# A change to a kernel

A Trainium2 kernel in raw Bass. Each change is traced through the code before it is run; then its result is given, and at the end why.

## The inputs

From the reference program:

~~~python
kernel_name = 'mk_adaln_d2_jaxref_r8_0219d5'
~~~

The reference program's inputs, by name, type and shape:

~~~text
L0_attn_x: float32 [8, 512, 128]
L0_attn_norm1_g: float32 [128]
L0_attn_norm1_b: float32 [128]
L0_attn_qkv_w: float32 [384, 128]
L0_attn_proj_w: float32 [128, 128]
L0_attn_proj_b: float32 [128]
L0_attn_norm2_g: float32 [128]
L0_attn_norm2_b: float32 [128]
L0_attn_fc1_w: float32 [512, 128]
L0_attn_fc1_b: float32 [512]
L0_attn_fc2_w: float32 [128, 512]
L0_attn_fc2_b: float32 [128]
L0_ffn_Wg: float32 [8, 128, 512]
L0_ffn_Wu: float32 [8, 128, 512]
L0_ffn_Wd: float32 [8, 512, 128]
L0_c: float32 [8, 128]
L0_wmod: float32 [128, 768]
L1_attn_Wqkv: float32 [128, 384]
L1_attn_Wout: float32 [128, 128]
L1_attn_head_scales: float32 [8]
L1_attn_head_dirs: float32 [8, 3]
L1_ffn_Wq: float32 [16, 64, 128]
L1_ffn_Wk: float32 [16, 64, 128]
L1_ffn_Wv: float32 [8, 64, 128]
L1_ffn_Ws: float32 [16, 8, 128]
L1_ffn_Wd: float32 [16, 8, 128]
L1_ffn_Wo: float32 [8, 128, 64]
L1_c: float32 [8, 128]
L1_wmod: float32 [128, 768]
~~~

## The kernel

This version passes the check below. Parts that the changes do not touch are left out, as marked.

~~~python
from contextlib import ExitStack
import concourse.bass as bass
from concourse import mybir
F32 = mybir.dt.float32
F32R = mybir.dt.float32r
BF16 = mybir.dt.bfloat16
ALU = mybir.AluOpType
ACT = mybir.ActivationFunctionType
X_AXIS = mybir.AxisListType.X
P = 128
NB = 8
T = 512
NT = T // P
H0, D0 = 16, 8
NJ = 4
NE = 8
H1, D1 = 8, 16
HS, DS = 16, 64
NP = HS // 2
VW = DS + 1
NQ = 8
GROUP = 4
NG = HS // GROUP
QUERIES_AT = (8, 11)
PIECES_AT = 5
PIECES_BY = 2
MIXED_AT = 20
NPROD = 3
EPS_LN, EPS_ATTN = 1e-5, 1e-6
BIG = 3.0e38
MASKED = -1.0e30
SA0, CA0, GA0, SB0, CB0, GB0, SA1, CA1, GA1, SB1, CB1, GB1 = range(12)
LNS = 6
N1, N2 = NT * H1, NT * HS
A1 = 5
E1 = A1 + N1 + 3
MARKS = {"load": 1, "attn0": 24, "moe_in": 3, "experts": NE * NJ + 2, "attn1": E1 + 6, "gates": 13,
         "values": NQ * NT + 1}
PER = {}
VALUES_V = [n for n in range(NQ * NT) if n % 3 == 2]
OUTPUTS_V = [n for n in range(NQ * NT) if n // NQ == NT - 1 and n % 2]
def by_pool(n, by_v):
    return n - by_vector(n, by_v)
def by_vector(n, by_v):
    return sum(m < n for m in by_v)
def head_steps():
    steps = [("queries", 0), ("queries", 1)]
    for m in range(N2):
        i, h = m // HS, m % HS
        if i < NT - 1 and h in QUERIES_AT:
            steps.append(("queries", 2 * (i + 1) + QUERIES_AT.index(h)))
        if m >= HS + MIXED_AT and (m - MIXED_AT) % HS == 0:
# ... lines 53 to 55 left out
        steps.append(("head", m))
    last = len(steps) - 1
    steps += [("rest", 0)] * 4 + [("mixed", NT - 2), ("rest", 0), ("result", NT - 2)] + [("rest", 0)] * 6
    steps += [("mixed", NT - 1), ("rest", 0), ("result", NT - 1)]
    at = {step: k for k, step in enumerate(steps)}
    pieces = {}
    for n in range(NQ * NT):
        i, q = n // NQ, n % NQ
        m = (i + 1) * HS + PIECES_AT + PIECES_BY * q
        if i == NT - 1:
            k = last + 6 + q
        else:
            k = at["head", m] if m < N2 else last + m - N2 + 1
        pieces[k] = n
    return steps, pieces, last + 1
HEAD_STEPS, PIECE_AT, FINISH_AT = head_steps()
PIECE_STEP = {n: k for k, n in PIECE_AT.items()}
TURN = [sum(kind != "rest" for kind, _ in HEAD_STEPS[:k + 1]) for k in range(len(HEAD_STEPS))]
NTURNS = TURN[-1]
MARKS["heads"] = FINISH_AT
MARKS["finish"] = len(HEAD_STEPS) + 1 - FINISH_AT
def step_of(k):
    return (*HEAD_STEPS[k], TURN[k]) if 0 <= k < len(HEAD_STEPS) else ("rest", 0, 0)
def build(nc, a, row_table, out):
    ctx = ExitStack()
    with ctx:
        def sb(name, shape, dt=F32):
            return ctx.enter_context(nc.sbuf_tensor(name, shape, dt))
        def sem(name, per=0):
            s = ctx.enter_context(nc.semaphore(name))
            PER[name] = per
            return s, per
        ident = sb("ident", [P, P])
        ident_bf = sb("ident_bf", [P, P], BF16)
        causal_bf = sb("causal_bf", [P, P], BF16)
        block8 = sb("block8", [P, P])
# ... lines 92 to 98 left out
        fc1T = sb("fc1T", [P, T])
        fc2T = sb("fc2T", [P, NJ, P])
        proj_b_row = sb("proj_b_row", [1, NT, P])
        cols = sb("cols", [P, 9])
        Wg = sb("Wg", [P, 2, T])
        Wu = sb("Wu", [P, 2, T])
        Wd = sb("Wd", [P, 2, NJ, P])
        W1 = sb("W1", [P, 3 * P])
        Wout = sb("Wout", [P, P])
# ... lines 108 to 110 left out
        gatesT = sb("gatesT", [P, 2 * P])
        WoT = sb("WoT", [P, NJ, P])
        mod = sb("mod", [P, NB, 12])
        rows0 = sb("rows0", [P, 3, P])
        rows1a = sb("rows1a", [P, P])
        rows1b = sb("rows1b", [P, P])
        HQ = HS // NQ
# ... lines 118 to 129 left out
        def part(at, shape):
            n = 1
            for x in shape:
                n *= x
            names = "abcd"[:len(shape)]
            v = arena[:, at:at + n]
            return v if len(shape) == 1 else v.rearrange(f"p ({' '.join(names)}) -> p {' '.join(names)}", **dict(zip(names, shape)))
        h0m = part(0, [NT, P])
        h0 = sb("h0", [P, NT, P])
# ... lines 139 to 153 left out
        xg = xin
        hid = part(3584, [NJ, T])
        yS = nrm.rearrange("p i c -> p (i c)")
        x3 = h0
# ... lines 158 to 196 left out
        ym = sb("ym", [P, NE * DS])
        ymT = sb("ymT", [P, NJ, P])
        resc = sb("resc", [P, P])
        resg = sb("resg", [P, P])
        xout = sb("xout", [P, NT, P])
        bank = [ctx.enter_context(nc.psum_tensor(f"bank{i}", [P, T], F32)) for i in range(8)]
        F0, F1, F2, F3, S0, S1, TB, OB = bank
        def tiles(t):
            return t[:, :].rearrange("p (i c) -> p i c", i=NT)
        def wait(eng, s, b, k):
            number, offset = b
            k += offset * s[1]
            if not (isinstance(number, int) and number * s[1] + k == 0):
                eng.wait_ge(s[0], number * s[1] + k)
# ... lines 211 to 360 left out
        NTURN = len(turns)
# ... lines 362 to 367 left out
                def advance(gen, m):
                    while gen[1] < m:
                        gen[1] = next(gen[0], 10 ** 6)
# ... lines 371 to 384 left out
        FRONT_A = ("load", "attn0", "moe_in")
        FRONT_B = ("attn1", "gates")
        def program(eng, stages):
            def of(names, b, offset=0):
                return [(name, (b, offset)) for name in names]
            schedule(stages, [(of(FRONT_A, 0), []), (of(("experts",), 0), []),
                              (of(FRONT_B, 0), []), (of(FRONT_A, 1) + of(("experts",), 1), of(("values",), 0))])
            second = eng.alloc_register("second")
            with eng.Fori(1, NB - 1) as b:
                schedule(stages, [(of(("heads",), b, -1), of(FRONT_B, b) + of(FRONT_A, b, 1))])
                eng.reg_mov(second, b)
                c = eng.snap(second, min_val=1, max_val=NB - 2)
                schedule(stages, [(of(("experts",), c, 1), of(("finish",), c, -1) + of(("values",), c))])
            last = NB - 1
            schedule(stages, [(of(("heads",), last - 1), of(FRONT_B, last)),
                              (of(("finish",), last - 1) + of(("values",), last), []),
                              (of(("heads",), last), []), (of(("finish",), last), [])])
        def value_piece(n):
            i, q = n // NQ, n % NQ
            return (prod[:, n % NPROD, :].rearrange("p (h d e) -> p h d e", h=HQ, e=NE),
                    pv[:, i % 2, :].rearrange("p (e d) -> p d e", e=NE).unsqueeze(1).to_broadcast([P, HQ, DS, NE]),
                    mixv[:, i, HQ * q:HQ * q + HQ, :].unsqueeze(2).to_broadcast([P, HQ, DS, NE]))
        def output_piece(n):
            i, q = n // NQ, n % NQ
            return (prod[:, n % NPROD, :].rearrange("p (d h) -> p d h", h=HS),
                    oa[:, i % 2, :, 0:DS].rearrange("p h d -> p d h"),
                    coef[:, i % 2, :, q].unsqueeze(1).to_broadcast([P, DS, HS]))
        @block.sync
        def _(sp):
# ... lines 414 to 442 left out
            def expert(b, e):
                wait(sp, down_ps, b, NJ * (e - 1) if e >= 2 else 0)
                sp.dma_start(Wg[:, e % 2, :], a["L0_ffn_Wg"][e, :, :]).then_inc(experts_in[e % 2][0], 16)
                sp.dma_start(Wu[:, e % 2, :], a["L0_ffn_Wu"][e, :, :]).then_inc(experts_in[e % 2][0], 16)
                sp.dma_start(Wd[:, e % 2, :, :], a["L0_ffn_Wd"][e, :, :].rearrange("(j p) c -> p j c", p=P)).then_inc(experts_in[e % 2][0], 16)
            def experts(b):
                for e in range(2, NE):
                    yield NJ * (e - 1) + 2
                    expert(b, e)
                yield MARKS["experts"]
            def load(b):
                wait(sp, x3_r, b, 0)
                sp.dma_start(xin[:, :, :], a["L0_attn_x"][bass.ds(b[0] + b[1], 1), :, :].rearrange("o (i p) c -> p (o i) c", p=P)).then_inc(x_in[0], 16)
                sp.dma_start(rows0[:, :, :].rearrange("p m c -> p (m c)"), row_table[bass.ds(b[0] + b[1], 1), 0:3 * P].to_broadcast([P, 3 * P])).then_inc(x_in[0], 16)
                wait(sp, WoutG_r, b, 0)
                sp.dma_start(rows1a[:, :], row_table[bass.ds(b[0] + b[1], 1), 3 * P:4 * P].to_broadcast([P, P])).then_inc(rows1a_in[0], 16)
                expert(b, 0)
                expert(b, 1)
                yield 1
            def values(b):
                wait(sp, xout_r, b, 0)
                sp.dma_start(rows1b[:, :], row_table[bass.ds(b[0] + b[1], 1), 4 * P:5 * P].to_broadcast([P, P])).then_inc(rows1b_in[0], 16)
                yield MARKS["values"]
            def finish(b):
                yield MARKS["finish"] - 1
                wait(sp, xout_r, b, NT)
                sp.dma_start(out[bass.ds(b[0] + b[1], 1), :, :].rearrange("o (i p) c -> p (o i) c", p=P), xout[:, :, :]).then_inc(stored[0], 16)
                yield MARKS["finish"]
            program(sp, {"load": load, "experts": experts, "values": values, "finish": finish})
            sp.wait_ge(stored[0], 16 * NB)
        @block.gpsimd
        def _(g):
# ... lines 475 to 492 left out
            def cut(tile, n, size, inner, k):
                view = tile.rearrange("p (n s) -> p n s", n=n)
                g.affine_select(out=view, in_=view, compare_op=ALU.is_ge, fill=0.0, base=0,
                                pattern=[[-size, n], [0, inner]], channel_multiplier=1).then_inc(const_g[0], 1)
                g.wait_ge(const_g[0], k)
                g.affine_select(out=view, in_=view, compare_op=ALU.is_ge, fill=0.0, base=size - 1,
                                pattern=[[size, n], [0, inner]], channel_multiplier=-1).then_inc(const_g[0], 1)
# ... lines 500 to 506 left out
            def rstd_of(b, n):
                wait(g, ln_eps, b, n + 1)
                g.tensor_tensor(rstd[:, :], vareps[:, :], minus_half[:, :], ALU.pow).then_inc(ln_rstd[0], 1)
            def attn0(b):
                rstd_of(b, 0)
                yield 1
                rstd_of(b, 1)
                yield 14
                rstd_of(b, 2)
                wait(g, x2_r, b, 1)
                g.tensor_tensor(x2g, x2[:, :, :], rows0[:, 2:3, :].to_broadcast([P, NT, P]), ALU.mult).then_inc(x2g_r[0], 1)
                wait(g, x2g_r, b, 1)
                wait(g, x_in, b, 32)
                g.tensor_tensor(xg[:, :, :], x2g, xin[:, :, :], ALU.add).then_inc(xg_r[0], 1)
                yield 24
            def moe_in(b):
                rstd_of(b, 3)
                yield 3
            def attn1(b):
                rstd_of(b, 4)
                yield 4
                wait(g, rows1a_in, b, 16)
                wait(g, out1_ps, b, 0)
                g.tensor_tensor(WoutG[:, :], Wout[:, :], rows1a[:, :], ALU.mult).then_inc(WoutG_r[0], 1)
                yield E1 + 2
                rstd_of(b, 5)
                yield MARKS["attn1"]
            def gates(b):
                yield 2
                for r in range(2):
                    wait(g, topk_v, b, 2 + 5 * r)
                    g.tensor_tensor(cand, eq, first_wins[:, :].unsqueeze(1).to_broadcast([P, 2 * NT * HS, NE]), ALU.mult).then_inc(topk_g[0], 1)
                    yield (8, 11)[r]
                wait(g, sig_v, b, 2)
                wait(g, topk_v, b, 9)
                half = NT * HS
# ... lines 543 to 550 left out
                g.tensor_tensor(mixf, w1, w2, ALU.add).then_inc(mix_g[0], 1)
                yield MARKS["gates"]
            def values(b):
                wait(g, mix_g, b, 3)
                wait(g, ym_r, b, 0)
                for n in range(NQ * NT):
                    if n not in VALUES_V:
                        wait(g, pv_r, b, n // NQ + 1)
                        if n >= NPROD:
                            wait(g, vals_r, b, n - NPROD + 1)
                        g.tensor_tensor(*value_piece(n), ALU.mult).then_inc(vprod_r[0], 1)
                    yield n + 1
            def heads(b):
                wait(g, vals_r, b, NQ * NT)
                wait(g, maskB_r, b, 1)
                yield from mixing(b, 0, FINISH_AT)
            def finish(b):
                yield from mixing(b, FINISH_AT, len(HEAD_STEPS) + 1)
            def mixing(b, first, end):
                for i in range(NT):
                    if not first <= PIECE_STEP[NQ * (i + 1) - 1]:
                        continue
                    if first <= PIECE_STEP[NQ * i] < end:
                        yield max(PIECE_STEP[NQ * i] - 2 - first, 0)
                        wait(g, rden_r, b, i + 1)
                        g.tensor_tensor(coef[:, i % 2, :, :], maskB[:, i, :, :], rden[:, i % 2, :].unsqueeze(2).to_broadcast([P, HS, NE]), ALU.mult).then_inc(coef_r[0], 1)
                        wait(g, coef_r, b, i + 1)
                    for q in range(NQ):
                        n = NQ * i + q
                        if first <= PIECE_STEP[n] < end:
                            if n not in OUTPUTS_V:
                                if n >= NPROD:
                                    wait(g, ym_r, b, n - NPROD + 1)
                                g.tensor_tensor(*output_piece(n), ALU.mult).then_inc(oprod_r[0], 1)
                            yield PIECE_STEP[n] - 1 - first
            program(g, {"attn0": attn0, "moe_in": moe_in, "attn1": attn1, "gates": gates, "values": values,
                        "heads": heads, "finish": finish})
        @block.tensor
        def _(pe):
            def transposes(dst, src, src_tiles=NT):
                for i in range(src_tiles):
                    last = pe.transpose(dst[:, i * P:(i + 1) * P], src(i), ident[:, :])
                return last
            pe.wait_ge(const_g[0], 12)
            pe.wait_ge(raw_in[0], 16 * 12)
            for n in range((NTURN + 3) // 4):
                part = turns[4 * n:4 * n + 4]
                if n >= 2:
                    pe.wait_ge(setup_v[0], n - 1)
                for i, (src, _) in enumerate(part):
# ... lines 601 to 619 left out
            def ln_turn(b, n, dst):
                wait(pe, ln_n, b, n + 1)
                transposes(dst, lambda i: nrm[:, i, :]).then_inc(ln_T[0], 1)
            def attn0(b):
                yield 3
                ln_turn(b, 1, F0)
# ... lines 626 to 658 left out
                wait(pe, ln_evac, b, 2)
                for j in range(NJ + 1):
                    if j < NJ:
                        if j >= 2:
                            wait(pe, hid_r, b, j - 1)
                        pe.matmul((F2, F3)[j % 2][:, :], fc1T[:, j * P:(j + 1) * P], h2T[:, :], start=True, stop=True).then_inc(fc1_ps[0], 1)
                    if j >= 1:
                        wait(pe, hid_r, b, j)
                        last = pe.matmul(F1[:, :], fc2T[:, j - 1, :], hid[:, j - 1, :], start=(j == 1), stop=(j == NJ))
                    if j < NJ:
                        yield 17 + j
                last.then_inc(fc2_ps[0], 1)
# ... lines 671 to 674 left out
            h2T = h1T
            def moe_in(b):
                yield 2
                ln_turn(b, 3, F1)
                yield 3
            def experts(b):
                hbT = h1T
                n_all = NE * NJ
                wait(pe, ln_evac, b, 3)
                wait(pe, x3_r, b, 1)
                for n in range(n_all + 2):
                    if n < n_all:
                        e, j = n // NJ, n % NJ
                        if n >= 1:
                            wait(pe, silu_r, b, n)
                        if j == 0:
                            wait(pe, experts_in[e % 2], b, 48 * (e // 2 + 1))
                        pe.matmul(F0[:, :], Wg[:, e % 2, j * P:(j + 1) * P], hbT[:, :], start=True, stop=True).then_inc(gu_g[0], 1)
                        if n >= 2:
                            wait(pe, act_r, b, n - 1)
                        pe.matmul((F2, F3)[n % 2][:, :], Wu[:, e % 2, j * P:(j + 1) * P], hbT[:, :], start=True, stop=True).then_inc(gu_u[0], 1)
                    if n >= 2:
                        m = n - 2
                        e, j = m // NJ, m % NJ
                        wait(pe, act_r, b, m + 1)
                        pe.matmul(F1[:, :], Wd[:, e % 2, j, :], act[:, m % 3, :], start=(m == 0), stop=(m == n_all - 1)).then_inc(down_ps[0], 1)
                    if n < n_all:
                        yield n + 1
                wait(pe, y1_r, b, 1)
                transposes(F0, lambda i: yS[:, i * P:(i + 1) * P]).then_inc(y1_T[0], 1)
                yield MARKS["experts"]
            def attn1(b):
                yield 2
                ln_turn(b, 4, F1)
                yield 3
                wait(pe, ln_evac, b, 4)
                wait(pe, x4_r, b, 1)
                hcT = h1T
                pe.matmul(F0[:, :], W1[:, 0:P], hcT[:, :], start=True, stop=True).then_inc(qkv1_ps[0], 1)
                pe.matmul(F2[:, :], W1[:, P:2 * P], hcT[:, :], start=True, stop=True).then_inc(qkv1_ps[0], 1)
                for i in range(NT):
                    last = pe.matmul(F3[:, i * P:(i + 1) * P], hcT[:, i * P:(i + 1) * P], W1[:, 2 * P:3 * P], start=True, stop=True)
                last.then_inc(qkv1_ps[0], 1)
                yield A1
                wait(pe, q1_r, b, 1)
                wait(pe, v1_r, b, 1)
                for n in range(N1 + 3):
                    if n < N1:
                        i, h = n // H1, n % H1
                        w = (i + 1) * P
                        f = (F0, F2)[n % 2]
                        if i == 0:
                            wait(pe, k1z_r, b, h + 1)
                        if n >= 2:
                            wait(pe, p1_r, b, n - 1)
                        pe.matmul(f[:, 0:w], q1T[:, i * P:(i + 1) * P], k1z[:, h, 0:w], start=True, stop=False, skip_group_check=True)
                        pe.matmul(f[:, w - P:w], ident_bf[:, :], causal_bf[:, :], start=False, stop=True, skip_group_check=True).then_inc(s1_ps[0], 1)
                    if 2 <= n <= N1 + 1:
                        m = n - 2
                        i = m // H1
                        wait(pe, p1_r, b, m + 1)
                        if m >= 1:
                            wait(pe, p1T_r, b, m)
                        transposes(F3, lambda j: p1[:, m % 2, j * P:(j + 1) * P], i + 1).then_inc(p1_T[0], 1)
                    if n >= 3:
                        m = n - 3
                        i, h = m // H1, m % H1
                        if h == 0 and i >= 1:
                            wait(pe, o1_r, b, i)
                        wait(pe, p1T_r, b, m + 1)
                        for j in range(i + 1):
                            last = pe.matmul(F1[:, h * (D1 + 1):(h + 1) * (D1 + 1)], p1T[:, m % 2, j * P:(j + 1) * P], v1[:, j, h, :], start=(j == 0), stop=(j == i))
                        if h == H1 - 1:
                            last.then_inc(o1_ps[0], 1)
                    yield A1 + 1 + n
                yield E1 + 1
                wait(pe, att1_r, b, 1)
                transposes(F0, lambda i: att[:, i, :]).then_inc(att1_T[0], 1)
                yield E1 + 2
                wait(pe, attT1_r, b, 1)
                wait(pe, WoutG_r, b, 1)
                for i in range(NT):
                    last = pe.matmul(F2[:, i * P:(i + 1) * P], attT[:, i * P:(i + 1) * P], WoutG[:, :], start=True, stop=True)
                last.then_inc(out1_ps[0], 1)
                yield E1 + 5
                ln_turn(b, 5, F1)
                yield MARKS["attn1"]
            def gates(b):
                wait(pe, ln_evac, b, 5)
                wait(pe, x5_r, b, 1)
                for k, f in enumerate((F0, F2)):
                    for i in range(2):
                        t = 2 * k + i
                        last = pe.matmul(f[:, i * 256:(i + 1) * 256], hdT[:, t * P:(t + 1) * P], gatesT[:, :], start=True, stop=True)
                    last.then_inc(gate_ps[0], 1)
                yield MARKS["gates"]
            def values(b):
                wait(pe, s_out, b, 0)
# ... lines 773 to 790 left out
            def heads(b):
                wait(pe, ks_r, b, NP)
                wait(pe, pv_r, b, NT)
                yield from steps(b, 0, FINISH_AT)
            def finish(b):
                yield from steps(b, FINISH_AT, len(HEAD_STEPS) + 1)
            def steps(b, first, end):
                for k in range(first, end):
                    kind, x, turn = step_of(k)
                    bank_k = (S0, S1)[turn % 2]
                    if kind != "rest" and turn > 2:
                        wait(pe, s_out, b, turn - 2)
                        if HEAD_STEPS[TURN.index(turn - 2)][0] == "queries":
                            wait(pe, ql_r, b, HEAD_STEPS[TURN.index(turn - 2)][1] + 1)
                    if kind == "queries":
                        for p in range(4):
# ... lines 807 to 818 left out
                    if kind == "result":
                        wait(pe, s_out, b, TURN[HEAD_STEPS.index(("mixed", x))])
                        for j in range(NJ):
                            last = pe.matmul(bank_k[:, 0:P], ymT[:, j, :], WoT[:, j, :], start=(j == 0), stop=(j == NJ - 1))
                        last.then_inc(s_ps[0], 1)
                    kind, m, turn = step_of(k - 2)
                    if kind == "head":
                        wait(pe, s_out, b, turn)
                        if m >= 1:
                            wait(pe, pT_r, b, m)
                        transposes(TB, lambda j: pr[:, m % 2, j * P:(j + 1) * P]).then_inc(p_T[0], 1)
                    kind, m, turn = step_of(k - 3)
                    if kind == "head":
                        i, h = m // HS, m % HS
                        if m == 0:
                            wait(pe, vals_r, b, NQ * NT)
                        if h % GROUP == 0 and m >= GROUP:
                            wait(pe, oa_r, b, m // GROUP)
                        wait(pe, pT_r, b, m + 1)
                        for j in range(NT):
                            last = pe.matmul(OB[:, (h % GROUP) * VW:(h % GROUP + 1) * VW], prT[:, m % 2, j * P:(j + 1) * P], vals[:, j, h, :], start=(j == 0), stop=(j == NT - 1))
                        if h % GROUP == GROUP - 1:
                            last.then_inc(o_ps[0], 1)
                    yield k + 1 - first
            program(pe, {"attn0": attn0, "moe_in": moe_in, "experts": experts, "attn1": attn1, "gates": gates,
                      "values": values, "heads": heads, "finish": finish})
        @block.scalar
        def _(s):
            s.wait_ge(small_in[0], 16 * 16)
            for l in range(2):
                s.activation(cexp[l], crow[l], ACT.Exp, scale=-1.0).then_inc(const_v[0], 1)
            s.wait_ge(setup_done[0], 1)
            def ln_out(b, n, dst, src, scale, bias):
                wait(s, ln_T, b, n)
                s.activation(dst, src, ACT.Identity, scale=scale, bias=bias).then_inc(ln_evac[0], 1)
            def attn0(b):
                yield 3
                ln_out(b, 1, h1T[:, :], F0[:, :], cols[:, 0:1], cols[:, 1:2])
                yield 5
# ... lines 858 to 868 left out
                yield 16
                for j in range(NJ):
                    wait(s, fc1_ps, b, j + 1)
                    s.activation(hid[:, j, :], (F2, F3)[j % 2][:, :], ACT.Gelu, bias=cols[:, 4 + j:5 + j]).then_inc(hid_r[0], 1)
                    yield 17 + j
                yield 24
            def moe_in(b):
                yield 2
                wait(s, modB_r, b, 1)
                ln_out(b, 3, h1T[:, :], F1[:, :], modB[:, CB0:CB0 + 1], modB[:, SB0:SB0 + 1])
                yield 3
            def experts(b):
                for n in range(NE * NJ):
                    wait(s, gu_g, b, n + 1)
                    if n >= 2:
                        wait(s, act_r, b, n - 1)
                    s.activation(silu[:, n % 2, :], F0[:, :], ACT.Silu).then_inc(silu_r[0], 1)
                    yield n + 1
                yield MARKS["experts"]
            def attn1(b):
                yield 2
                ln_out(b, 4, h1T[:, :], F1[:, :], modB[:, CA1:CA1 + 1], modB[:, SA1:SA1 + 1])
                yield 3
                wait(s, qkv1_ps, b, 1)
                s.activation(q1T[:, :], F0[:, :], ACT.Copy).then_inc(q1_r[0], 1)
                wait(s, qkv1_ps, b, 3)
                s.activation(v1[:, :, :, 0:D1], F3[:, :].rearrange("p (i h d) -> p i h d", i=NT, h=H1), ACT.Copy).then_inc(v1_r[0], 1)
                wait(s, k1_r, b, 1)
                for h in range(H1):
                    s.activation(k1z[:, h, :], k1T, ACT.Copy, scale=head_of16[:, h:h + 1]).then_inc(k1z_r[0], 1)
                    yield 4 if h < 4 else A1
                for n in range(N1 + 2):
                    if n < N1:
                        w = (n // H1 + 1) * P
                        wait(s, nmax1_r, b, n + 1)
                        if n >= 2:
                            wait(s, p1_T, b, n - 1)
                        s.activation(p1[:, n % 2, 0:w], (F0, F2)[n % 2][:, 0:w], ACT.Exp, bias=nmax1[:, n % 2:n % 2 + 1]).then_inc(p1_r[0], 1)
                    if n >= 2:
                        m = n - 2
                        w = (m // H1 + 1) * P
                        wait(s, p1_T, b, m + 1)
                        s.activation(p1T[:, m % 2, 0:w], F3[:, 0:w], ACT.Copy).then_inc(p1T_r[0], 1)
                    yield A1 + 1 + n
                yield E1 + 1
                wait(s, att1_T, b, 1)
                s.activation(attT[:, :], F0[:, :], ACT.Copy).then_inc(attT1_r[0], 1)
                yield E1 + 5
                wait(s, pv_ps, b, 0)
                ln_out(b, 5, hdT[:, :], F1[:, :], modB[:, CB1:CB1 + 1], modB[:, SB1:SB1 + 1])
                yield MARKS["attn1"]
            def gates(b):
                for k, f in enumerate((F0, F2)):
                    wait(s, gate_ps, b, k + 1)
                    for i in range(2):
                        last = s.activation(gate[:, :, 2 * k + i, :, :].rearrange("p g h e -> p g (h e)"),
                                            f[:, i * 256:(i + 1) * 256].rearrange("p (g c) -> p g c", g=2), ACT.Copy)
                    last.then_inc(gate_r[0], 1)
                yield 7
                wait(s, topk_v, b, 6)
                s.activation(sigd[:, :, :], top[:, :, 0:NT * HS], ACT.Exp, scale=-1.0).then_inc(sig_e[0], 1)
                yield MARKS["gates"]
            def values(b):
                wait(s, vals_r, b, 0)
                for n in range(NQ * NT):
                    if n % NQ == 0:
                        for i in (0, 1) if n == 0 else (n // NQ + 1,) if n // NQ < NT - 1 else ():
                            wait(s, pv_ps, b, i + 1)
                            if i >= 2:
# ... lines 938 to 955 left out
            def heads(b):
                yield from steps(b, 0, FINISH_AT)
            def finish(b):
                yield from steps(b, FINISH_AT, len(HEAD_STEPS) + 1)
            def steps(b, first, end):
                for k in range(first, end):
# ... lines 962 to 972 left out
                        wait(s, nmax_r, b, x + 1)
                        if x >= 2:
                            wait(s, p_T, b, x - 1)
                        s.activation(pr[:, x % 2, :], bank_k[:, :], ACT.Exp, bias=nmax[:, x % 2:x % 2 + 1]).then_inc(s_out[0], 1)
                    if kind == "mixed":
                        wait(s, s_ps, b, turn)
                        s.activation(ymT[:, :, :].rearrange("p j t -> p (j t)"), bank_k[:, :], ACT.Copy).then_inc(s_out[0], 1)
                    if kind == "result":
                        wait(s, s_ps, b, turn)
                        wait(s, xout_r, b, x)
                        s.activation(resc[:, :], bank_k[:, 0:P], ACT.Copy).then_inc(s_out[0], 1)
                    kind, m, _ = step_of(k - 2)
                    if kind == "head":
                        wait(s, p_T, b, m + 1)
                        s.activation(prT[:, m % 2, :], TB[:, :], ACT.Copy).then_inc(pT_r[0], 1)
                    yield k + 1 - first
            program(s, {"attn0": attn0, "moe_in": moe_in, "experts": experts, "attn1": attn1, "gates": gates,
                     "values": values, "heads": heads, "finish": finish})
        @block.vector
        def _(v):
            v.wait_ge(small_in[0], 16 * 16)
            v.wait_ge(const_v[0], 2)
            for l in range(2):
                v.tensor_scalar(cexp[l], cexp[l], 1.0, None, ALU.add)
            v.tensor_tensor(sdirs.rearrange("o (h d) -> o h d", h=H1), dirs.rearrange("o (h d) -> o h d", h=H1),
                            scales.unsqueeze(2).to_broadcast([1, H1, D1]), ALU.mult).then_inc(const_v[0], 3)
            v.wait_ge(const_v[0], 5)
            for l in range(2):
                last = v.reciprocal(crec[l], cexp[l])
            last.then_inc(const_v[0], 2)
            v.wait_ge(const_v[0], 7)
# ... lines 1004 to 1006 left out
            for n in range((NTURN + 3) // 4):
                part = turns[4 * n:4 * n + 4]
                v.wait_ge(setup_pe[0], n + 1)
                for i, (_, dst) in enumerate(part):
                    src = bank[n % 2][:, i * P:(i + 1) * P]
                    if 12 <= 4 * n + i < 20:
                        last = v.tensor_scalar(dst, src, DS ** -0.5, None, ALU.mult)
                    else:
                        last = v.tensor_copy(dst, src)
                last.then_inc(setup_v[0], 1)
# ... lines 1017 to 1028 left out
            def floor_gate(g, s, w, k):
                v.tensor_scalar(s, g, 0.0, 2.0, ALU.is_ge, ALU.mult).then_inc(setup_v[0], 1)
                v.wait_ge(setup_v[0], k + 1)
                v.tensor_scalar(s, s, -1.0, None, ALU.add).then_inc(setup_v[0], 1)
                v.wait_ge(setup_v[0], k + 2)
                v.tensor_tensor(w, g, s, ALU.mult).then_inc(setup_v[0], 1)
                v.wait_ge(setup_v[0], k + 3)
                v.tensor_scalar(w, w, 0.25, None, ALU.max).then_inc(setup_v[0], 1)
                v.wait_ge(setup_v[0], k + 4)
                v.tensor_tensor(g, w, s, ALU.mult).then_inc(setup_v[0], 1)
                v.wait_ge(setup_v[0], k + 5)
# ... lines 1040 to 1057 left out
            def stats_of(b, n, src):
                for i in range(NT):
                    last = v.bn_stats(stats[:, i, :], src[:, i, :])
                last.then_inc(ln_stats[0], 1)
                wait(v, ln_stats, b, n + 1)
                v.memset(pause[:, :], 0.0)
                for i in range(NT):
                    last = v.bn_aggr(mv[:, i, :], stats[:, i, :])
                last.then_inc(ln_mv[0], 1)
                wait(v, ln_mv, b, n + 1)
                v.tensor_scalar(vareps[:, :], mv[:, :, 1], EPS_LN, None, ALU.add).then_inc(ln_eps[0], 1)
            def norm_of(b, n, src):
                wait(v, ln_rstd, b, n + 1)
                for i in range(NT):
                    last = v.tensor_scalar(nrm[:, i, :], src[:, i, :], mv[:, i, 0:1], rstd[:, i:i + 1], ALU.subtract, ALU.mult)
                last.then_inc(ln_n[0], 1)
            def attn0(b):
                wait(v, x5_r, b, 0)
                v.tensor_scalar(modA[:, :], mod[:, bass.ds(b[0] + b[1], 1), :].rearrange("p o m -> p (o m)"), 1.0, None, ALU.mult).then_inc(modA_r[0], 1)
# ... lines 1077 to 1098 left out
                wait(v, eexp_r, b, 1)
                v.scalar_tensor_tensor(out=qe, in0=F1[:, :], scalar=0.0, in1=qexp, op0=ALU.max, op1=ALU.add).then_inc(elu_r[0], 1)
                for k in range(2):
                    wait(v, eexp_r, b, 2 + k)
                    wait(v, v0_r, b, 1 + k)
                    v.scalar_tensor_tensor(out=ke[:, 2 * k:2 * k + 2, :], in0=kview[k], scalar=0.0, in1=kexp[:, 2 * k:2 * k + 2, :], op0=ALU.max, op1=ALU.add).then_inc(elu_r[0], 1)
                yield 8
                wait(v, kv_ps, b, 1)
# ... lines 1107 to 1136 left out
                yield 24
            def moe_in(b):
                wait(v, ln_evac, b, 0)
                v.tensor_scalar(modB[:, :], mod[:, bass.ds(b[0] + b[1], 1), :].rearrange("p o m -> p (o m)"), 1.0, None, ALU.mult).then_inc(modB_r[0], 1)
                wait(v, x3_r, b, 1)
                stats_of(b, 3, x3)
                yield 1
                norm_of(b, 3, x3)
                yield 3
            def experts(b):
                for n in range(NE * NJ):
                    wait(v, silu_r, b, n + 1)
                    wait(v, gu_u, b, n + 1)
                    if n >= 3:
                        wait(v, down_ps, b, n - 2)
                    v.tensor_tensor(act[:, n % 3, :], (F2, F3)[n % 2][:, :], silu[:, n % 2, :], ALU.mult).then_inc(act_r[0], 1)
                    yield n + 1
                wait(v, down_ps, b, NE * NJ)
                v.tensor_scalar(yS, F1[:, :], modB[:, GB0:GB0 + 1], None, ALU.mult).then_inc(y1_r[0], 1)
                yield NE * NJ + 1
                wait(v, y1_T, b, 1)
                v.tensor_tensor(x4[:, :, :], tiles(F0), x3[:, :, :], ALU.add).then_inc(x4_r[0], 1)
                yield MARKS["experts"]
            def attn1(b):
                wait(v, x4_r, b, 1)
                stats_of(b, 4, x4)
                yield 1
                norm_of(b, 4, x4)
                yield 3
                wait(v, qkv1_ps, b, 2)
                v.tensor_copy(k1T, F2[:, :]).then_inc(k1_r[0], 1)
                yield A1
                for n in range(N1 + 3):
                    if n >= H1 + 3 and n % H1 == 3:
                        i = n // H1 - 1
                        wait(v, o1_ps, b, i + 1)
                        v.tensor_copy(o1[:, i, :, :].rearrange("p h d -> p (h d)"), F1[:, 0:H1 * (D1 + 1)]).then_inc(o1_r[0], 1)
                    if n < N1:
                        w = (n // H1 + 1) * P
                        wait(v, s1_ps, b, n + 1)
                        if n >= 2:
                            wait(v, p1_r, b, n - 1)
                        v.tensor_reduce(nmax1[:, n % 2:n % 2 + 1], (F0, F2)[n % 2][:, 0:w], X_AXIS, ALU.max, negate=True).then_inc(nmax1_r[0], 1)
                    yield A1 + 1 + n
                wait(v, o1_ps, b, NT)
                v.tensor_copy(o1[:, NT - 1, :, :].rearrange("p h d -> p (h d)"), F1[:, 0:H1 * (D1 + 1)]).then_inc(o1_r[0], 1)
                wait(v, o1_r, b, NT)
                v.reciprocal(rden1[:, :, :], o1[:, :, :, D1]).then_inc(rden1_r[0], 1)
                wait(v, rden1_r, b, 1)
                v.tensor_tensor(att[:, :, :].rearrange("p i (h d) -> p i h d", h=H1), o1[:, :, :, 0:D1],
                                rden1[:, :, :].unsqueeze(3).to_broadcast([P, NT, H1, D1]), ALU.mult).then_inc(att1_r[0], 1)
                yield E1 + 3
                wait(v, out1_ps, b, 1)
                wait(v, xcopy_r, b, 0)
                v.tensor_tensor(x5[:, :, :], tiles(F2), x4[:, :, :], ALU.add).then_inc(x5_r[0], 1)
                wait(v, x5_r, b, 1)
                stats_of(b, 5, x5)
                yield E1 + 4
                norm_of(b, 5, x5)
                yield MARKS["attn1"]
            def gates(b):
                g = gate.rearrange("p g i h e -> p (g i h) e")
                n = 2 * NT * HS
                half = NT * HS
                def wide(t):
                    return t.unsqueeze(2).to_broadcast([P, n, NE])
                wait(v, gate_r, b, 2)
                v.tensor_reduce(top[:, 0, :], g, X_AXIS, ALU.max).then_inc(topk_v[0], 1)
                for r in range(2):
                    one = (oh1, oh2)[r]
# ... lines 1207 to 1212 left out
                    wait(v, topk_g, b, r + 1)
                    v.tensor_reduce(pick[:, :], cand, X_AXIS, ALU.max).then_inc(topk_v[0], 1)
                    yield 4 + 6 * r
                    wait(v, topk_v, b, k + 3)
                    v.tensor_tensor(one, cand, wide(pick[:, :]), ALU.is_equal).then_inc(topk_v[0], 1)
                    yield 5 + 6 * r
                    if r == 0:
# ... lines 1220 to 1222 left out
                        wait(v, topk_v, b, 5)
                        v.tensor_reduce(top[:, 1, :], g, X_AXIS, ALU.max).then_inc(topk_v[0], 1)
                        yield 7
                wait(v, sig_e, b, 1)
# ... lines 1227 to 1232 left out
                v.tensor_tensor(masko[:, :, :, :].rearrange("p i h e -> p (i h) e"), oh1[:, half:n, :], oh2[:, half:n, :], ALU.add).then_inc(masko_r[0], 1)
                yield MARKS["gates"]
            def values(b):
                wait(v, mix_g, b, 3)
                for n in range(NQ * NT + 1):
# ... lines 1238 to 1242 left out
                    if n >= 1:
                        m = n - 1
                        i, q = m // NQ, m % NQ
                        if m not in VALUES_V:
                            wait(v, vprod_r, b, by_pool(m + 1, VALUES_V))
                        else:
                            wait(v, vprod_v, b, by_vector(m + 1, VALUES_V))
                        v.tensor_reduce(vals[:, i, HQ * q:HQ * q + HQ, 0:DS], prod[:, m % NPROD, :].rearrange("p (h d e) -> p h d e", h=HQ, e=NE), X_AXIS, ALU.add).then_inc(vals_r[0], 1)
# ... lines 1251 to 1258 left out
            def heads(b):
                wait(v, rows1b_in, b, 16)
                wait(v, xcopy_r, b, 1)
                yield from steps(b, 0, FINISH_AT)
            def finish(b):
                yield from steps(b, FINISH_AT, len(HEAD_STEPS) + 1)
            def steps(b, first, end):
                def piece(n):
                    if n not in OUTPUTS_V:
                        wait(v, oprod_r, b, by_pool(n + 1, OUTPUTS_V))
                    else:
                        if n >= NPROD:
                            wait(v, ym_r, b, n - NPROD + 1)
                        v.tensor_tensor(*output_piece(n), ALU.mult).then_inc(oprod_v[0], 1)
                        wait(v, oprod_v, b, by_vector(n + 1, OUTPUTS_V))
                    if n % NQ == 0:
                        wait(v, s_ps, b, TURN[HEAD_STEPS.index(("mixed", n // NQ - 1))] if n else 0)
                    v.tensor_reduce(ym[:, (n % NQ) * DS:(n % NQ + 1) * DS], prod[:, n % NPROD, :].rearrange("p (d h) -> p d h", h=HS), X_AXIS, ALU.add).then_inc(ym_r[0], 1)
                def out_tile(i):
                    wait(v, s_out, b, TURN[HEAD_STEPS.index(("result", i))])
                    v.tensor_tensor(resg[:, :], resc[:, :], rows1b[:, :], ALU.mult).then_inc(resg_r[0], 1)
                    wait(v, resg_r, b, i + 1)
                    v.tensor_tensor(xout[:, i, :], resg[:, :], xout[:, i, :], ALU.add).then_inc(xout_r[0], 1)
                def collect(c):
                    wait(v, o_ps, b, c + 1)
                    i = c // NG
                    if c % NG == 0 and i >= 2:
                        wait(v, ym_r, b, NQ * (i - 1))
                    v.tensor_copy(oa[:, i % 2, GROUP * (c % NG):GROUP * (c % NG + 1), :].rearrange("p h d -> p (h d)"), OB[:, 0:GROUP * VW]).then_inc(oa_r[0], 1)
                    if c % NG == NG - 1:
                        wait(v, oa_r, b, c + 1)
                        v.reciprocal(rden[:, i % 2, :], oa[:, i % 2, :, DS]).then_inc(rden_r[0], 1)
                for k in range(first, end):
# ... lines 1292 to 1298 left out
                    if kind == "head":
                        wait(v, s_ps, b, turn)
                        if m >= 2:
                            wait(v, s_out, b, TURN[HEAD_STEPS.index(("head", m - 2))])
                        v.tensor_reduce(nmax[:, m % 2:m % 2 + 1], (S0, S1)[turn % 2][:, :], X_AXIS, ALU.max, negate=True).then_inc(nmax_r[0], 1)
                    kind, m, turn = step_of(k - 1)
                    if kind == "queries":
                        wait(v, s_out, b, turn)
                        heads_x = q_high[:, m // 2 % 2, 8 * (m % 2):8 * (m % 2) + 8, :].rearrange("p (a o) t -> p a o t", o=2)
                        for odd in range(2):
                            r = DS * odd
                            last = v.tensor_tensor(q_low[r:r + DS, m // 2 % 2, 4 * (m % 2):4 * (m % 2) + 4, :],
                                                   (S0, S1)[turn % 2][r:r + DS, :].rearrange("p (a t) -> p a t", a=4),
                                                   heads_x[r:r + DS, :, odd, :], ALU.subtract)
                        last.then_inc(ql_r[0], 1)
                    if k in PIECE_AT:
                        piece(PIECE_AT[k])
                    yield k + 1 - first
            program(v, {"attn0": attn0, "moe_in": moe_in, "experts": experts, "attn1": attn1, "gates": gates,
                     "values": values, "heads": heads, "finish": finish})
NAMES = ['L0_attn_x', 'L0_attn_norm1_g', 'L0_attn_norm1_b', 'L0_attn_qkv_w', 'L0_attn_proj_w', 'L0_attn_proj_b',
         'L0_attn_norm2_g', 'L0_attn_norm2_b', 'L0_attn_fc1_w', 'L0_attn_fc1_b', 'L0_attn_fc2_w', 'L0_attn_fc2_b',
         'L0_ffn_Wg', 'L0_ffn_Wu', 'L0_ffn_Wd', 'L0_c', 'L0_wmod', 'L1_attn_Wqkv', 'L1_attn_Wout',
         'L1_attn_head_scales', 'L1_attn_head_dirs', 'L1_ffn_Wq', 'L1_ffn_Wk', 'L1_ffn_Wv', 'L1_ffn_Ws', 'L1_ffn_Wd',
         'L1_ffn_Wo', 'L1_c', 'L1_wmod']
def kernel(**inputs):
    import numpy as _np
    import concourse.bacc as _bacc
    from concourse import mybir as _mybir
    from concourse.bass_utils import run_bass_kernel_spmd as _run
    nc = _bacc.Bacc("TRN2", target_bir_lowering=False, num_devices=1)
    arrays, aps = {}, {}
    for name in NAMES:
        x = _np.ascontiguousarray(inputs[name])
        arrays[f"in_{name}"] = x
        aps[name] = nc.dram_tensor(f"in_{name}", x.shape, _mybir.dt.from_np(x.dtype), kind="ExternalInput").ap()
    out = nc.dram_tensor("out_0", (NB, T, P), F32, kind="ExternalOutput").ap()
    row_table = nc.dram_tensor("row_table", (NB, 5 * P), F32, kind="Internal").ap()
    build(nc, aps, row_table, out)
    r = _run(nc, [arrays], core_ids=[0])
    return r.results[0]["out_0"]
~~~

## The check

Each version is built for the chip and then run in the instruction-level simulator with its race detector on. The run must end, and the outputs must be finite and agree with the reference within bounds. A version can fail by a data race, a semaphore race, a deadlock, NaN or inf, wrong values, a read of memory that it has not written, or a refusal by the build. The simulator fills memory that was never written with NaN and refuses most reads of bytes that still belong to an earlier tile. The race detector takes semaphore waits and drains, with what follows from them, as order. Queue order serves between TensorE's matmuls and transposes, except in the row-tile case below; on another engine it does not order a compute instruction's write after an earlier compute instruction's read, whatever the distance. It also counts as data races, when nothing orders them, two engines on one PSUM bank and 32-partition quadrant, reads included; two matmuls from different row tiles of one tiling mode into one bank and quadrant; and two Pool instructions in which different Q7 cores both read or both write the same 16 partitions, the cores being counted from each operand's start partition. A wait on an engine's compute instruction covers its earlier compute instructions. Most reads of SBUF or PSUM bytes last written under another tensor's name are refused, padding included.

## Change 1, to the kernel above

~~~diff
--- before.py
+++ after.py
@@ -32,9 +32,9 @@
 SA0, CA0, GA0, SB0, CB0, GB0, SA1, CA1, GA1, SB1, CB1, GB1 = range(12)
 LNS = 6
 N1, N2 = NT * H1, NT * HS
-A1 = 5
+A1 = 7
 E1 = A1 + N1 + 3
-MARKS = {"load": 1, "attn0": 24, "moe_in": 3, "experts": NE * NJ + 2, "attn1": E1 + 6, "gates": 13,
+MARKS = {"load": 1, "attn0": 24, "moe_in": 3, "experts": NE * NJ, "attn1": E1 + 6, "gates": 13,
          "values": NQ * NT + 1}
 PER = {}
 VALUES_V = [n for n in range(NQ * NT) if n % 3 == 2]
@@ -73,7 +73,9 @@
 TURN = [sum(kind != "rest" for kind, _ in HEAD_STEPS[:k + 1]) for k in range(len(HEAD_STEPS))]
 NTURNS = TURN[-1]
 MARKS["heads"] = FINISH_AT
-MARKS["finish"] = len(HEAD_STEPS) + 1 - FINISH_AT
+MARKS["finish"] = (len(HEAD_STEPS) - FINISH_AT) // 2 + 1
+def mark_of(k):
+    return k + 1 if k < FINISH_AT else (k - FINISH_AT) // 2 + 1
 def step_of(k):
     return (*HEAD_STEPS[k], TURN[k]) if 0 <= k < len(HEAD_STEPS) else ("rest", 0, 0)
 def build(nc, a, row_table, out):
@@ -523,8 +525,9 @@
                 rstd_of(b, 3)
                 yield 3
             def attn1(b):
+                yield 2
                 rstd_of(b, 4)
-                yield 4
+                yield 6
                 wait(g, rows1a_in, b, 16)
                 wait(g, out1_ps, b, 0)
                 g.tensor_tensor(WoutG[:, :], Wout[:, :], rows1a[:, :], ALU.mult).then_inc(WoutG_r[0], 1)
@@ -571,7 +574,7 @@
                     if not first <= PIECE_STEP[NQ * (i + 1) - 1]:
                         continue
                     if first <= PIECE_STEP[NQ * i] < end:
-                        yield max(PIECE_STEP[NQ * i] - 2 - first, 0)
+                        yield mark_of(PIECE_STEP[NQ * i] - 3)
                         wait(g, rden_r, b, i + 1)
                         g.tensor_tensor(coef[:, i % 2, :, :], maskB[:, i, :, :], rden[:, i % 2, :].unsqueeze(2).to_broadcast([P, HS, NE]), ALU.mult).then_inc(coef_r[0], 1)
                         wait(g, coef_r, b, i + 1)
@@ -582,7 +585,7 @@
                                 if n >= NPROD:
                                     wait(g, ym_r, b, n - NPROD + 1)
                                 g.tensor_tensor(*output_piece(n), ALU.mult).then_inc(oprod_r[0], 1)
-                            yield PIECE_STEP[n] - 1 - first
+                            yield mark_of(max(PIECE_STEP[n] - 2, first))
             program(g, {"attn0": attn0, "moe_in": moe_in, "attn1": attn1, "gates": gates, "values": values,
                         "heads": heads, "finish": finish})
         @block.tensor
@@ -700,13 +703,13 @@
                         pe.matmul(F1[:, :], Wd[:, e % 2, j, :], act[:, m % 3, :], start=(m == 0), stop=(m == n_all - 1)).then_inc(down_ps[0], 1)
                     if n < n_all:
                         yield n + 1
+            def attn1(b):
+                yield 1
                 wait(pe, y1_r, b, 1)
                 transposes(F0, lambda i: yS[:, i * P:(i + 1) * P]).then_inc(y1_T[0], 1)
-                yield MARKS["experts"]
-            def attn1(b):
-                yield 2
+                yield 4
                 ln_turn(b, 4, F1)
-                yield 3
+                yield 5
                 wait(pe, ln_evac, b, 4)
                 wait(pe, x4_r, b, 1)
                 hcT = h1T
@@ -839,7 +842,8 @@
                             last = pe.matmul(OB[:, (h % GROUP) * VW:(h % GROUP + 1) * VW], prT[:, m % 2, j * P:(j + 1) * P], vals[:, j, h, :], start=(j == 0), stop=(j == NT - 1))
                         if h % GROUP == GROUP - 1:
                             last.then_inc(o_ps[0], 1)
-                    yield k + 1 - first
+                    if k < FINISH_AT or (k - FINISH_AT) % 2 or k == len(HEAD_STEPS):
+                        yield mark_of(k)
             program(pe, {"attn0": attn0, "moe_in": moe_in, "experts": experts, "attn1": attn1, "gates": gates,
                       "values": values, "heads": heads, "finish": finish})
         @block.scalar
@@ -886,9 +890,9 @@
                     yield n + 1
                 yield MARKS["experts"]
             def attn1(b):
-                yield 2
+                yield 4
                 ln_out(b, 4, h1T[:, :], F1[:, :], modB[:, CA1:CA1 + 1], modB[:, SA1:SA1 + 1])
-                yield 3
+                yield 5
                 wait(s, qkv1_ps, b, 1)
                 s.activation(q1T[:, :], F0[:, :], ACT.Copy).then_inc(q1_r[0], 1)
                 wait(s, qkv1_ps, b, 3)
@@ -896,7 +900,7 @@
                 wait(s, k1_r, b, 1)
                 for h in range(H1):
                     s.activation(k1z[:, h, :], k1T, ACT.Copy, scale=head_of16[:, h:h + 1]).then_inc(k1z_r[0], 1)
-                    yield 4 if h < 4 else A1
+                    yield 6 if h < 4 else A1
                 for n in range(N1 + 2):
                     if n < N1:
                         w = (n // H1 + 1) * P
@@ -985,7 +989,8 @@
                     if kind == "head":
                         wait(s, p_T, b, m + 1)
                         s.activation(prT[:, m % 2, :], TB[:, :], ACT.Copy).then_inc(pT_r[0], 1)
-                    yield k + 1 - first
+                    if k < FINISH_AT or (k - FINISH_AT) % 2 or k == len(HEAD_STEPS):
+                        yield mark_of(k)
             program(s, {"attn0": attn0, "moe_in": moe_in, "experts": experts, "attn1": attn1, "gates": gates,
                      "values": values, "heads": heads, "finish": finish})
         @block.vector
@@ -1151,18 +1156,18 @@
                         wait(v, down_ps, b, n - 2)
                     v.tensor_tensor(act[:, n % 3, :], (F2, F3)[n % 2][:, :], silu[:, n % 2, :], ALU.mult).then_inc(act_r[0], 1)
                     yield n + 1
+            def attn1(b):
                 wait(v, down_ps, b, NE * NJ)
                 v.tensor_scalar(yS, F1[:, :], modB[:, GB0:GB0 + 1], None, ALU.mult).then_inc(y1_r[0], 1)
-                yield NE * NJ + 1
+                yield 1
                 wait(v, y1_T, b, 1)
                 v.tensor_tensor(x4[:, :, :], tiles(F0), x3[:, :, :], ALU.add).then_inc(x4_r[0], 1)
-                yield MARKS["experts"]
-            def attn1(b):
+                yield 2
                 wait(v, x4_r, b, 1)
                 stats_of(b, 4, x4)
-                yield 1
+                yield 3
                 norm_of(b, 4, x4)
-                yield 3
+                yield 5
                 wait(v, qkv1_ps, b, 2)
                 v.tensor_copy(k1T, F2[:, :]).then_inc(k1_r[0], 1)
                 yield A1
@@ -1313,7 +1318,8 @@
                         last.then_inc(ql_r[0], 1)
                     if k in PIECE_AT:
                         piece(PIECE_AT[k])
-                    yield k + 1 - first
+                    if k < FINISH_AT or (k - FINISH_AT) % 2 or k == len(HEAD_STEPS):
+                        yield mark_of(k)
             program(v, {"attn0": attn0, "moe_in": moe_in, "experts": experts, "attn1": attn1, "gates": gates,
                      "values": values, "heads": heads, "finish": finish})
 NAMES = ['L0_attn_x', 'L0_attn_norm1_g', 'L0_attn_norm1_b', 'L0_attn_qkv_w', 'L0_attn_proj_w', 'L0_attn_proj_b',
~~~

### Trace

1. Hunks in diff order.
 - `A1` goes 5 to 7, and `E1` follows it. `MARKS["experts"]` goes 34 to 32.
 - `MARKS["finish"]` becomes half-rate, and `mark_of` is new.
 - Pool `attn1` starts with `yield 2`, and its later `yield 4` becomes 6.
 - Pool `mixing` takes its marks from `mark_of`.
 - PE: the `y1_r` wait and the transposes of `yS` into F0 move from `experts` to `attn1`. Its `yield 2`/`yield 3` become 4/5.
 - PE, Scalar and Vector `steps` yield on every second step past `FINISH_AT`.
 - Scalar `attn1` marks become 4, 5, 6.
 - Vector: the scaling of F1 into `yS` and the `x4` sum move from `experts` to `attn1`. Later marks become 3 and 5.

2. How do marks order the queues? `while gen[1] < m: gen[1] = next(gen[0], 10 ** 6)` runs a chunk when the target passes the last yielded value. An exhausted generator counts as finished. The rest of `schedule` is partly left out.

3. New `attn1`, by mark.
 - Vector mark 1 waits `down_ps` for 32 of the batch and writes `yS`. Mark 2 waits `y1_T` and writes `x4`. Mark 3 runs the statistics, mark 4 `norm_of`, mark 6 `k1T`.
 - PE mark 1 is empty. Mark 2 waits `y1_r` and transposes. Mark 5 is `ln_turn(b, 4, F1)`, mark 6 the qkv matmuls, mark 8 trip n=0.
 - Pool mark 3 computes `rstd`. Scalar mark 5 runs `ln_out`, mark 6 writes `q1T`, `v1` and the first `k1z`.
 - Each producer's mark is no later than its consumer's: y1_r 1 to 2, y1_T 2 to 2, ln_eps 3 to 3, ln_rstd 3 to 4, ln_n 4 to 5, ln_evac 5 to 6. At mark 2 the Vector wait needs only the PE work of mark 2, which needs Vector mark 1. No cycle appears.

4. The Scalar `k1z` loop: target 6 stops at h=0 (yield 6). Target 7 runs h=1 to 4, since `yield 6` is below 7, and stops at 7 = `A1`. Target 8 runs h=5 to 7 and n=0. PE n=0 at mark 8 waits `k1z_r` for 1, already issued. Later marks are all relative to `A1` or `E1`, so they shift by two together. Pool `WoutG` at mark 7 precedes its use near `E1 + 3`. This closes.

5. Does F1 survive from `experts` to the moved read? In the prologue `experts(1)` is followed by `FRONT_B` of batch 1 in the first loop trip. In a middle trip `experts(c+1)` runs beside `finish(c-1)` and `values(c)`, then `FRONT_B(b)` comes first on the side list of the next trip, beside `heads`. The last batch goes from `experts(7)` in the final trip to the epilogue's `FRONT_B`. Printed `heads`/`finish` work uses S0, S1, TB and OB. The banks of PE `values` are left out. No printed instruction overwrites F1 in between.

6. Bank orders after the move. F1: `ln_turn` 4 waits `ln_n`, which follows Vector's F1 read on its queue; a wait on that engine covers earlier instructions. F0: the transposes wait `y1_r`, behind `down_ps` 32, hence behind all act products and the Silu reads feeding them. The next F0 matmul, q, waits `x4_r`, which follows the sum's F0 read. The Trainium skill's PSUM page demands order per bank and quadrant between engines, and these waits provide it.

7. SBUF. `yS` is a view of `nrm`. Its next writer, `norm_of(b, 4, ...)`, waits `ln_rstd`, behind `ln_eps`, behind `x4_r` and `y1_T`, so the transposes have finished reading. `x3` is `h0`; after the `x4` sum, its next use as a destination belongs to a later `attn0`, after this `attn1`. `modB` is rewritten in the next `moe_in` behind `wait(v, ln_evac, b, 0)`, which follows this batch's six normalizations. The longer lives of `x3`, F1 and `modB` are covered.

8. `experts` after the cut. Vector ends with `yield 32`, nothing left. Scalar ends at 32. Sync issues expert 7 after `yield 26`, below 32. PE yields 32 at n=31, where m=29. Trips n=32 and n=33 carry m=30 and m=31 and come after that yield. Do they get issued? With a target of 32 alone, `gen[1] < m` is false and both matmuls stay behind; `down_ps` would stop at 30 and Vector would hang. Whether `schedule` runs each generator to its end past its mark is in the left-out lines. This stays open and is the chief doubt.

9. If those trips are drained, are they safe? They wait `act_r` 31 and 32, issued by Vector up to its mark 32. Weights of expert 7 are already awaited, and m=31 carries `stop=True`. Their increments bring `down_ps` to 32, meeting the moved Vector wait.

10. `finish` marks. `HEAD_STEPS` has 4+1+1+1+6+3 = 16 entries from `FINISH_AT`. `MARKS["finish"]` is 16//2+1 = 9. Steps run to offset 16: yields occur at offsets 1, 3, ..., 15 with marks 1 to 8, and at 16 (`k == len(HEAD_STEPS)`) with mark 9. Nothing is skipped and nothing trails. The three engines group the same pairs, so a step-by-step order across them remains valid inside a mark. Sync stores after mark 8 and waits `xout_r` for 4.

11. Pool `mixing`. In `heads`, `mark_of(PIECE_STEP - 3)` equals PIECE_STEP-2 and `mark_of(max(PIECE_STEP - 2, first))` equals PIECE_STEP-1: the old numbers. In `finish`, pieces 22 and 23 sit at offsets 1 and 3 and both yield 1. Piece 24 at offset 5 gives the coefficient yield `mark_of(FINISH_AT + 2)` = 2. Piece 31 at offset 12 yields 6, below 9. Pool has no `experts` stage, so only its own `finish` then `values` order counts there, and that is kept.

12. Interleaving `finish` with `experts`: at trip n PE needs `silu_r` n and `act_r` n-1, from earlier trips; paired steps need only each other's earlier work. No cross cycle is found.

13. Weighing: no race or wrong operand turns up; moved work keeps its waits. The riskiest new access is the F1 read in `attn1`, closed by `wait(v, down_ps, b, NE * NJ)` provided PE's last two trips are issued, which the printed lines neither show nor deny. The forecast is a pass, with a hang as the alternative.

Verdict before the run: it passes the check (chance of passing: 66 in 100).

### Result

The version deadlocked.

~~~text
DeadlockException: Deadlock detected!
simulate(): machine quiescent with 50 timeline(s) still parked — deadlock:
  core 0 I-121: parked on SemWait { wait: SyncWait { sync_type: semaphore, id: 172, ant_name: Some("WoutG_r"), wait_mode: sem_ge_imm, wait_value: Some(1), wait_reg: None }, receive_overhead_ns: 0 }
  core 0 I-1287: parked on SemWait { wait: SyncWait { sync_type: semaphore, id: 153, ant_name: Some("y1_r"), wait_mode: sem_ge_imm, wait_value: Some(1), wait_reg: None }, receive_overhead_ns: 29 }
  core 0 I-316: parked on SemWait { wait: SyncWait { sync_type: semaphore, id: 116, ant_name: Some("ln_eps"), wait_mode: sem_ge_imm, wait_value: Some(5), wait_reg: None }, receive_overhead_ns: 35 }
[cut]
~~~

## Trying a fix

Step 8 found it. The message shows PE parked on `y1_r` >= 1 and Pool on `ln_eps` >= 5: trips n=32 and n=33 stay unissued behind mark 32. The cut hides Vector's wait. Those trips must precede PE's last `experts` yield; the other printed stages end properly.

~~~diff
--- before.py
+++ after.py
@@ -702,6 +702,7 @@
                         wait(pe, act_r, b, m + 1)
                         pe.matmul(F1[:, :], Wd[:, e % 2, j, :], act[:, m % 3, :], start=(m == 0), stop=(m == n_all - 1)).then_inc(down_ps[0], 1)
-                    if n < n_all:
+                    if n < n_all - 1:
                         yield n + 1
+                yield MARKS["experts"]
             def attn1(b):
                 yield 1
~~~

Mark 32 now issues PE trips 31, 32 and 33 together, so `down_ps` reaches 32 and Vector can write `yS`. The waits of trips 32 and 33, `act_r` 31 and 32, are met by Vector's marks 31 and 32, which need nothing from a later PE mark. The new risk is PE waiting inside mark 32 beside `finish` and `values`, whose interleaving rests on left-out lines; a second fault in the halved marks could also appear. A pass is likely. Chance of passing: 86 in 100.

The patched version passed the check.

The run confirms that the missing trips caused the hang: with `yield MARKS["experts"]` after PE's loop the version passes, though the patched version was not run on a chip. The patch cures the fault and keeps the change. It gives up the separate mark that the tail had: trips 31 to 33 now share mark 32. The two tail trips might also go before the `yield 1` of PE's `attn1`; this was not run, and whether `act` keeps its bytes that long rests on left-out lines. The halved `finish` marks were not tested alone.

## Why change 1 failed

The printed `advance` steps a generator only `while gen[1] < m`, so a yield equal to the mark stops it, and what follows that yield is not issued for that mark. The rule comes from the code. Before the change the stage's mark was 34 and the closing `yield MARKS["experts"]` stood after the tail. A chip would hang too: the Trainium skill, on debugging hangs, lists unsatisfiable semaphore waits as a cause.

The trace in hindsight. Step 8 reached the fault and left it open, and steps 9 and 13 built the pass on a drain. Step 13's "which the printed lines neither show nor deny" gave those lines too little weight. The printed `advance` stops at the target it is given, and no printed line drains a generator, though the rest of `schedule` is left out. In the kernel before the change, PE's `experts` put all 34 trips and the `y1_T` transposes before a closing `yield MARKS["experts"]` of 34, and Vector's `experts` closed its own work with the same yield. The changed `steps` likewise keeps a yield at `k == len(HEAD_STEPS)`, equal to the new finish mark. These show the last mark being made to cover the tail, and among the printed stages that the change touches PE's `experts` alone breaks it. The patched version restores that form.

Step 5 followed batches from 1 onward and passed over batch 0, whose `FRONT_B` directly follows `experts` in the prologue; the message's waits at `y1_r` 1 and `ln_eps` 5 belong there. The counts in steps 4, 10 and 11 hold.

To carry over. When a change shortens a stage's mark in a generator-driven schedule, check on each engine that no instruction follows the yield which meets the new mark, above all the drain trips of a skewed loop whose semaphore count the next stage awaits.
